# A change to a kernel

A Trainium2 kernel in raw Bass for eight cores. Each change is traced through the code before it is run; then its result is given, and at the end why.

## The inputs

The reference program's inputs, by name, type and shape, before any split over the cores:

~~~text
dense_ctx: float32 [1024, 16]
ids: int32 [1024, 39]
tbl_0: float32 [12500, 16]
tbl_1: float32 [125000, 16]
tbl_2: float32 [1250, 16]
tbl_3: float32 [1250, 16]
tbl_4: float32 [12500, 16]
tbl_5: float32 [1000, 16]
tbl_6: float32 [1250, 16]
tbl_7: float32 [12500, 16]
tbl_8: float32 [12500, 16]
tbl_9: float32 [125000, 16]
tbl_10: float32 [1250, 16]
tbl_11: float32 [12500, 16]
tbl_12: float32 [12500, 16]
tbl_13: float32 [125000, 16]
tbl_14: float32 [12500, 16]
tbl_15: float32 [1250, 16]
tbl_16: float32 [1250, 16]
tbl_17: float32 [1250, 16]
tbl_18: float32 [1000, 16]
tbl_19: float32 [1250, 16]
tbl_20: float32 [12500, 16]
tbl_21: float32 [12500, 16]
tbl_22: float32 [125000, 16]
tbl_23: float32 [125000, 16]
tbl_24: float32 [125000, 16]
tbl_25: float32 [1250, 16]
tbl_26: float32 [125000, 16]
tbl_27: float32 [125000, 16]
tbl_28: float32 [125000, 16]
tbl_29: float32 [1250, 16]
tbl_30: float32 [1250, 16]
tbl_31: float32 [1000, 16]
tbl_32: float32 [1250, 16]
tbl_33: float32 [125000, 16]
tbl_34: float32 [12500, 16]
tbl_35: float32 [1000, 16]
tbl_36: float32 [1250, 16]
tbl_37: float32 [12500, 16]
tbl_38: float32 [125000, 16]
W_top1: float32 [272, 512]
b_top1: float32 [512]
W_top2: float32 [512, 256]
b_top2: float32 [256]
W_top3: float32 [256, 1]
L0_rec_W0: float32 [1521, 128]
L0_rec_W1: float32 [4992, 128]
~~~

## The kernel

This version passes the check below. Parts that the changes do not touch are left out, as marked.

~~~python
import concourse.bass as bass
from concourse import mybir
from contextlib import ExitStack
import itertools
CORES = 8
BATCH, FIELDS, DIM, CIN = 1024 // CORES, 39, 16, 128
DENSE, HID1, HID2 = 16, 512, 256
P = 128
COLS = 512
CHUNK_B = COLS // DIM
CHUNKS = BATCH // CHUNK_B
BLOCKS = COLS // P
BLOCK_B = P // DIM
GW = FIELDS + 1
SPLIT = 3
NEAR_J = 10
NEAR_P = 125
NEAR_W = NEAR_J * DIM + 1
NEAR = 17
NEAR_PER_BANK = COLS // NEAR_W
NEAR_BANKS = -(-NEAR // NEAR_PER_BANK)
NEAR_PIECES = [(0, 4), (4, 12), (12, 17)]
NEAR_ROWS = P
SPREAD_BANK = 3
NEAR_RUNS = [(0, 1, 3), (1, 1, 3), (2, 1, 3), (3, 2, 3), (5, 1, 2)]
SUMMED_BANKS = (1, 2)
EARLY = 27
LATE = FIELDS - EARLY
EARLY_ROWS = SPLIT * EARLY
ALL_ROWS = SPLIT * FIELDS
REPS = 6
PRODUCTS = [(0, 1), (0, 2), (1, 2), (0, 3), (1, 3), (2, 3), (4, 5)]
FIRST, SECOND = 3, 4
TILES = FIRST + SECOND
EARLY_TILES = [(c, t) for c in range(CHUNKS) for t in range(FIRST)]
LATE_TILES = [(c, t) for c in range(CHUNKS) for t in range(FIRST, TILES)]
TILE_ORDER = EARLY_TILES + LATE_TILES
PROD_SLOTS = 16
REP_BANK = {(0, 0): 4, (0, 1): 5, (0, 2): 3, (1, 0): 2, (1, 1): 4, (1, 2): 5, (2, 0): 6, (2, 1): 7,
            (2, 2): 4, (3, 0): 5, (3, 1): 6, (3, 2): 7,
            (0, 3): 4, (0, 4): 5, (0, 5): 5, (1, 3): 6, (1, 4): 5, (1, 5): 5,
            (2, 3): 4, (2, 4): 5, (2, 5): 5, (3, 3): 6, (3, 4): 5, (3, 5): 5}
KEPT_ORDER = [(c, r) for c in range(CHUNKS) for r in range(FIRST)] + [(c, 4) for c in range(CHUNKS)]
REP_ORDER = [(0, 0), (0, 1), (0, 2), (1, 0), (1, 1), (1, 2), (2, 0), (2, 1), (2, 2), (3, 0), (3, 1), (3, 2)] + \
    [(c, r) for c in range(CHUNKS) for r in range(FIRST, REPS)]
GRAM_BANK = [[7, 0, 7, 0], [7, 1, 0, 7], [7, 2, 1, 0], [7, 3, 4, 6]]
WARM_START, WARM_SPREAD, WARM_NEAR, WARM_TURNED = 7, 1, 7, 3
LATE_A = 35
GROUPS = [(0, 9, 0, EARLY), (NEAR, EARLY, 0, EARLY), (9, 15, 0, EARLY), (15, NEAR, 0, EARLY),
          (EARLY, LATE_A, EARLY_ROWS, LATE), (LATE_A, FIELDS, EARLY_ROWS, LATE)]
SPLIT_STEPS = [(0, 0), (1, 0), (0, 1), (2, 0), (3, 0), (1, 1), (2, 1), (3, 1), (4, 0), (4, 1), (5, 0), (5, 1)]
EARLY_STEPS = 8
def part_row(field, part):
    return part * EARLY + field if field < EARLY else EARLY_ROWS + part * LATE + field - EARLY
def field_rows():
    points = list(itertools.product(range(3), repeat=3))
    at = {x: i for i, x in enumerate(points)}
    directions = [v for v in points if any(v) and next(c for c in v if c) == 1]
    quads, squared = [], set()
    for k, v in enumerate(directions):
        seen = set()
        for x in points:
            if x in seen:
                continue
            line = [tuple((a + t * b) % 3 for a, b in zip(x, v)) for t in range(3)]
            seen.update(line)
            a, b, c = (at[y] for y in line)
            quads.append((a, b, c, EARLY + k if k < LATE else a))
            if k >= LATE:
                squared.add(a)
    rest = [i for i in range(EARLY) if i not in squared]
    quads += [(a, a, b, b) for a, b in zip(rest[::2], rest[1::2])]
    quads += [(0, 0, 0, 0)] * (P - len(quads))
    pairs = [(a, b) for a in range(EARLY, FIELDS) for b in range(a, FIELDS)]
    pairs += [(EARLY, EARLY)] * (P - len(pairs))
    return [[q[r] for q in quads] for r in range(4)] + [[p[r] for p in pairs] for r in range(2)]
def tile_done(c, t):
    return TILE_ORDER.index((c, t)) + 1
def rep_done(c, r):
    return REP_ORDER.index((c, r)) + 1
def gram_done(c, q):
    return c * BLOCKS + q + 1
def build(nc, a, tables, out):
    fp32, fp32r, bf16, i32 = mybir.dt.float32, mybir.dt.float32r, mybir.dt.bfloat16, mybir.dt.int32
    ALU, ACT, AXIS = mybir.AluOpType, mybir.ActivationFunctionType, mybir.AxisListType
    M1, M2 = HID1 // P, HID2 // P
    ctx = ExitStack()
    with ctx:
        def sb(name, shape, dt=fp32):
            return ctx.enter_context(nc.sbuf_tensor(name, shape, dt))
        def sem(name):
            return ctx.enter_context(nc.semaphore(name))
        ids_sb = sb("ids_sb", [P, FIELDS], i32)
        ids_near = sb("ids_near", [P, NEAR])
        numbers_sb = sb("numbers_sb", [P, 1 + NEAR_J + NEAR])
        middle_sb, items_sb = numbers_sb[:, 0:1], numbers_sb[:, 1:1 + NEAR_J]
        near_ids = sb("near_ids_sb", [NEAR_ROWS, BATCH], i32)
        near_ids_parts = sb("near_ids_parts", [NEAR_ROWS, BATCH], bf16)
        near_ids_hi = sb("near_ids_hi", [NEAR_ROWS, BATCH], bf16)
        near_sel = sb("near_sel", [NEAR_ROWS, NEAR], bf16)
        table_load = sb("table_load", [1, 1])
        item = sb("item", [P, NEAR])
        item_mask = sb("item_mask", [P, NEAR, NEAR_J])
        emb = sb("emb", [P, FIELDS, DIM])
        parts = sb("parts", [P, DIM, ALL_ROWS], bf16)
        early_t = sb("early_t", [EARLY_ROWS, BATCH, DIM], bf16)
        all_t = sb("all_t", [ALL_ROWS, BATCH, DIM], bf16)
        kept = sb("kept", [P, CHUNKS, FIRST, COLS])
        masked = kept[:, 0:CHUNKS // 2, :, :].rearrange("p c r n -> p (c r n)")[:, 0:NEAR_BANKS * NEAR_PER_BANK * NEAR_J * DIM]\
# ... lines 110 to 121 left out
        distance = room[:, NEAR * NEAR_W:NEAR * (NEAR_W + BATCH)].rearrange("p (t b) -> p t b", b=BATCH)
# ... lines 123 to 128 left out
        id_f = sb("id_f", [P, P])
# ... lines 130 to 142 left out
        banks = ctx.enter_context(nc.psum_tensor("banks", [P, 8, COLS], fp32))
        def x1_t_ps(c, q):
            return banks[:, c, q * CIN:(q + 1) * CIN]
        def rep_ps(c, r):
            return banks[:, REP_BANK[c, r], :]
        EMB_T_CHUNKS = [(0, 3), (3, 4)]
        def emb_t_ps(i):
            c0, c1 = EMB_T_CHUNKS[i]
            return banks[:, 6 + i, 0:(c1 - c0) * BLOCKS * FIELDS].rearrange("p (c q m) -> p c q m", q=BLOCKS, m=FIELDS)
        def block_ps(c, q):
            return banks[:, GRAM_BANK[c][q], 0:BLOCK_B * GW]
        HALF_D = DIM // 2
        COPIED = [[slice(0, CHUNK_B), slice(CHUNK_B, 2 * CHUNK_B), slice(2 * CHUNK_B, BATCH)],
                  [slice(0, CHUNK_B), slice(CHUNK_B, BATCH)]]
        def parts_ps(g):
            return banks[:, 6 + g, :].bitcast(bf16).rearrange("p (d b) -> p d b", b=P)
        ids_wide = banks[:, SPREAD_BANK:, :].rearrange("p k n -> p (k n)")[:, 0:NEAR * BATCH]\
            .rearrange("p (t b) -> p t b", b=BATCH)
        SUMMED = slice(SUMMED_BANKS[0] * NEAR_PER_BANK, (SUMMED_BANKS[-1] + 1) * NEAR_PER_BANK)
        near_sum_ps = banks[:, 6, 0:len(SUMMED_BANKS) * NEAR_PER_BANK * DIM].rearrange("p (t d) -> p t d", d=DIM)
        def near_ps(bank, k):
            return banks[:, bank, 0:k * NEAR_W].rearrange("p (t w) -> p t w", w=NEAR_W)
        w0b_ps = [banks[:, 0, 0:COLS], banks[:, 1, 0:TILES * CIN - COLS]]
        w0_flat, w0a_flat, w0b_flat = (x[:, :, :].rearrange("p t o -> p (t o)") for x in (w0, w0a, w0b))
        W0_PIECES = [(0, COLS), (COLS, TILES * CIN)]
        z2_ps = banks[:, 4, 0:BATCH]
        def h1_ps(m):
            return banks[:, (0, 1, 2, 5)[m], 0:BATCH]
        def h2_ps(m):
            return banks[:, (3, 6)[m], 0:BATCH]
        y_ps = banks[0:1, 7, 0:BATCH]
        ids_loaded = sem("ids_loaded")
        near_ids_loaded, near_sel_ready = sem("near_ids_loaded"), sem("near_sel_ready")
        near_ids_rounded, near_ids_split = sem("near_ids_rounded"), sem("near_ids_split")
        ids_spread = sem("ids_spread")
        near_loaded = [sem(f"near_loaded{i}") for i in range(len(NEAR_PIECES))]
        numbers_loaded, table_loaded = sem("numbers_loaded"), sem("table_loaded")
        sel_loaded, id_loaded, mask_loaded = sem("sel_loaded"), sem("id_loaded"), sem("mask_loaded")
        w0_loaded, w1_loaded, top_loaded = sem("w0_loaded"), sem("w1_loaded"), sem("top_loaded")
        y_stored = sem("y_stored")
        early_gathered = sem("early_gathered")
        late_gathered = [sem(f"late_gathered{i}") for i in range(2)]
        ids_near_ready, warm_ready = sem("ids_near_ready"), sem("warm_ready")
        distance_ready, one_hot_ready = sem("distance_ready"), sem("one_hot_ready")
        near_picked = sem("near_picked")
        item_ready, item_mask_ready = sem("item_ready"), sem("item_mask_ready")
        masked_ready, near_done = sem("masked_ready"), sem("near_done")
        near_pe_summed = sem("near_pe_summed")
        near_copied = sem("near_copied")
        rounded, rest_split = sem("rounded"), sem("rest_split")
        sel_ready, id_ready, diag_ones = sem("sel_ready"), sem("id_ready"), sem("diag_ones")
        w0b_passed, w0_summed = sem("w0b_passed"), sem("w0_summed")
        parts_turned = sem("parts_turned")
        parts_t_ready = [sem(f"parts_t_ready{i}") for i in range(2)]
        parts_t_act_ready = [sem(f"parts_t_act_ready{i}") for i in range(2)]
# ... lines 198 to 206 left out
        def chunk_cols(parts_t, rows, c):
            return parts_t[0:rows, c * CHUNK_B:(c + 1) * CHUNK_B, :].rearrange("p b d -> p (b d)")
        def split_view(g):
            f0, f1, base, width = GROUPS[g]
            at = f0 if f0 < EARLY else f0 - EARLY
            part = [parts[:, :, base + s * width + at:base + s * width + at + f1 - f0] for s in range(SPLIT)]
            return emb[:, f0:f1, :].rearrange("p f d -> p d f"), part
        def kept_rep(c, r):
            return kept[:, c, r, :] if r < FIRST else kept_late[:, c, :]
        def prod_of(c, t):
            return prod[:, TILE_ORDER.index((c, t)) % PROD_SLOTS, :]
        def wait_kept(engine, c, r):
            engine.wait_ge(kept_ready, KEPT_ORDER.index((c, r)) + 1)
        def wait_product(engine, c, t):
            engine.wait_ge(prod_ready, tile_done(c, t))
        block = ctx.enter_context(nc.Block())
        @block.sync
        def _(sp):
            sp.dma_start(ids_sb[:, :], a["ids"]).then_inc(ids_loaded, 16)
            sp.dma_start(near_ids[:, :], a["near_ids"]).then_inc(near_ids_loaded, 16)
            sp.dma_start(numbers_sb[:, :], a["numbers"]).then_inc(numbers_loaded, 16)
            for i, (f0, f1) in enumerate(NEAR_PIECES):
                sp.dma_start(near_sb[:, f0:f1, :], a["near"][:, f0:f1, :]).then_inc(near_loaded[i], 16)
            sp.dma_start(id_f[:, :], a["ident"]).then_inc(id_loaded, 16)
            sp.dma_start(sel_f[:, :], a["sel"]).then_inc(sel_loaded, 16)
            sp.dma_start(w0a[:, :, :], a["w0a"]).then_inc(w0_loaded, 16)
            sp.dma_start(w0b[:, :, :], a["w0b"]).then_inc(w0_loaded, 16)
            sp.dma_start(mask[:, :], a["block_mask"]).then_inc(mask_loaded, 16)
            sp.wait_ge(early_gathered, 16 * (EARLY - NEAR))
            sp.wait_ge(late_gathered[0], 16 * (LATE_A - EARLY))
            sp.wait_ge(late_gathered[1], 16 * (FIELDS - LATE_A))
            sp.dma_start(w1_sb[:, :, :], a["w1"]).then_inc(w1_loaded, 16)
            sp.dma_start(wt1_z[:, :, :], a["wt1"][0:2 * P, :].rearrange("(k p) n -> p k n", p=P)).then_inc(top_loaded, 16)
            sp.dma_start(wt1_d[:, :], a["wt1"][2 * P:2 * P + DENSE, :]).then_inc(top_loaded, 16)
            sp.dma_start(dense_sb[:, :], a["dense_t"]).then_inc(top_loaded, 16)
            sp.dma_start(wt2_sb[:, :, :], a["wt2"].rearrange("(k p) n -> p k n", p=P)).then_inc(top_loaded, 16)
            sp.dma_start(b1_sb[:, :], a["b1"]).then_inc(top_loaded, 16)
            sp.dma_start(b2_sb[:, :], a["b2"]).then_inc(top_loaded, 16)
            sp.dma_start(wt3_sb[:, :], a["wt3"]).then_inc(top_loaded, 16)
            sp.wait_ge(y_ready, 1)
            sp.dma_start(out.rearrange("b a -> a b"), y_sb[:, :]).then_inc(y_stored, 16)
            sp.wait_ge(y_stored, 16)
        @block.gpsimd
        def _(pool):
            pool.wait_ge(ids_loaded, 16)
            for f in range(NEAR, FIELDS):
                pool.indirect_dma_start(emb[:, f, :], None, tables[f - NEAR],
                                        bass.IndirectOffsetOnAxis(ap=ids_sb[:, f:f + 1], axis=0)
                                        ).then_inc(early_gathered if f < EARLY else late_gathered[0 if f < LATE_A else 1], 16)
            pool.wait_ge(mask_loaded, 16)
            for c in range(CHUNKS):
                nc.gpsimd.tensor_copy(emb_diag[:, c, :, :, FIELDS],
                                      mask[:, None, :].broadcast_to([P, BLOCKS, BLOCK_B])).then_inc(diag_ones, 1)
            for c in range(CHUNKS):
                pool.wait_ge(emb_t_copied, 1 if c < EMB_T_CHUNKS[0][1] else 2)
                nc.gpsimd.tensor_tensor(emb_diag[:, c, :, :, 0:FIELDS],
                                        emb_t[:, c, :, None, :].broadcast_to([P, BLOCKS, BLOCK_B, FIELDS]),
                                        mask[:, None, :, None].broadcast_to([P, BLOCKS, BLOCK_B, FIELDS]),
                                        ALU.mult).then_inc(diag_ready, 1)
        @block.vector
        def _(dve):
            def multiply(c, t):
                r, s = PRODUCTS[t]
                n = TILE_ORDER.index((c, t))
                wait_kept(dve, c, r)
                if (c, s) in KEPT_ORDER:
                    wait_kept(dve, c, s)
                else:
                    dve.wait_ge(rep_ready, rep_done(c, s))
                if n >= PROD_SLOTS:
                    dve.wait_ge(tile_added, n - PROD_SLOTS + 1)
                nc.vector.tensor_tensor(prod_of(c, t), kept_rep(c, r), rep_ps(c, s), ALU.mult).then_inc(prod_ready, 1)
            def rest(g, step):
                e, part = split_view(g)
                dve.wait_ge(rounded, SPLIT_STEPS.index((g, step)) + 1)
                dst = e if step == 0 else part[2]
                nc.vector.tensor_tensor(dst, e, part[step], ALU.subtract).then_inc(rest_split, 1)
            def parts_copy(turn, piece, rows, dst):
                dve.wait_ge(parts_turned, 2 * turn + 2)
                b = COPIED[turn][piece]
                nc.vector.tensor_copy(dst[:, b, HALF_D:DIM],
                                      parts_ps(1)[0:rows, :, b].rearrange("p d b -> p b d")).then_inc(parts_t_ready[turn], 1)
            def near_hot(i):
                f0, f1 = NEAR_PIECES[i]
                dve.wait_ge(distance_ready, i + 1)
                nc.vector.tensor_scalar(one_hot[:, f0:f1, :], distance[:, f0:f1, :], NEAR_J / 2, None,
                                        ALU.is_lt).then_inc(one_hot_ready, 1)
            def near_item(n):
                bank0, count, k = NEAR_RUNS[n]
                f0, f1 = bank0 * NEAR_PER_BANK, bank0 * NEAR_PER_BANK + count * k
                first_rows = banks[:, bank0:bank0 + count, 0:k * NEAR_W].rearrange(
                    "p a (t w) -> p a t w", w=NEAR_W)[:, :, :, NEAR_W - 1]
                dve.wait_ge(near_picked, bank0 + count)
                nc.vector.tensor_tensor(item[:, f0:f1].rearrange("p (a t) -> p a t", t=k),
                                        ids_near[:, f0:f1].rearrange("p (a t) -> p a t", t=k), first_rows,
                                        ALU.subtract).then_inc(item_ready, 1)
            def near_item_mask(n):
                bank0, count, k = NEAR_RUNS[n]
                f0, f1 = bank0 * NEAR_PER_BANK, bank0 * NEAR_PER_BANK + count * k
                dve.wait_ge(item_ready, n + 1)
                nc.vector.tensor_tensor(item_mask[:, f0:f1, :],
                                        item[:, f0:f1, None].broadcast_to([P, f1 - f0, NEAR_J]),
                                        items_sb[:, None, :].broadcast_to([P, f1 - f0, NEAR_J]),
                                        ALU.is_equal).then_inc(item_mask_ready, 1)
            def near_mask(n, bank):
                k, b0 = NEAR_RUNS[n][2], bank * NEAR_PER_BANK
                rows = near_ps(bank, k)[:, :, 0:NEAR_J * DIM].rearrange("p t (j d) -> p t j d", d=DIM)
                dve.wait_ge(item_mask_ready, n + 1)
                nc.vector.tensor_tensor(masked[:, bank, 0:k, :, :], rows,
                                        item_mask[:, b0:b0 + k, :, None].broadcast_to([P, k, NEAR_J, DIM]),
                                        ALU.mult).then_inc(masked_ready, 1)
            def near_sum(n, bank):
                k, b0 = NEAR_RUNS[n][2], bank * NEAR_PER_BANK
                dve.wait_ge(masked_ready, bank + 1)
                nc.vector.tensor_reduce(emb[:, b0:b0 + k, :],
                                        masked[:, bank, 0:k, :, :].rearrange("p t j d -> p t d j"),
                                        AXIS.X, ALU.add).then_inc(near_done, 1)
            nc.vector.memset(warm[:, :], 0.0).then_inc(warm_ready, 1)
            dve.wait_ge(ids_loaded, 16)
            nc.vector.tensor_copy(ids_near[:, :], ids_sb[:, 0:NEAR]).then_inc(ids_near_ready, 1)
            dve.wait_ge(near_ids_loaded, 16)
            nc.vector.tensor_copy(near_ids_hi[:, :], near_ids[:, :]).then_inc(near_ids_rounded, 1)
            nc.vector.tensor_copy(near_ids_parts[:, :], near_ids[:, :]).then_inc(near_ids_split, 1)
            dve.wait_ge(near_ids_rounded, 1)
            dve.wait_ge(near_ids_split, 1)
            nc.vector.tensor_tensor(near_ids_parts[32:64, :], near_ids[32:64, :], near_ids_hi[32:64, :],
                                    ALU.subtract).then_inc(near_ids_split, 1)
            dve.wait_ge(numbers_loaded, 16)
            nc.vector.tensor_copy(near_sel[:, :], numbers_sb[0:NEAR_ROWS, 1 + NEAR_J:]).then_inc(near_sel_ready, 1)
            dve.wait_ge(ids_near_ready, 1)
            near_hot(0)
            near_hot(1)
            near_item(0)
            near_item_mask(0)
            near_mask(0, 0)
            near_item(1)
            near_hot(2)
            near_item_mask(1)
            near_item(2)
            near_item_mask(2)
            near_sum(0, 0)
            near_mask(1, 1)
            near_mask(2, 2)
            near_item(3)
            near_item_mask(3)
            near_mask(3, 3)
            near_mask(3, 4)
            near_item(4)
            near_item_mask(4)
            near_sum(3, 3)
            near_mask(4, 5)
            near_sum(3, 4)
            rest(0, 0)
            near_sum(4, 5)
            dve.wait_ge(early_gathered, 16 * (EARLY - NEAR))
            rest(1, 0)
            rest(0, 1)
            rest(2, 0)
            rest(3, 0)
            rest(1, 1)
            rest(2, 1)
            rest(3, 1)
            dve.wait_ge(w0_loaded, 32)
            for i, (k0, k1) in enumerate(W0_PIECES):
                dve.wait_ge(w0b_passed, i + 1)
                nc.vector.tensor_tensor(w0_flat[:, k0:k1], w0a_flat[:, k0:k1], w0b_ps[i], ALU.add).then_inc(w0_summed, 1)
            parts_copy(0, 0, EARLY_ROWS, early_t)
            parts_copy(0, 1, EARLY_ROWS, early_t)
            multiply(0, 0)
            parts_copy(0, 2, EARLY_ROWS, early_t)
            multiply(0, 1)
            multiply(0, 2)
            for c in range(1, CHUNKS - 1):
                for t in range(FIRST):
                    multiply(c, t)
            dve.wait_ge(late_gathered[0], 16 * (LATE_A - EARLY))
            rest(4, 0)
            multiply(3, 0)
            rest(4, 1)
            multiply(3, 1)
            multiply(3, 2)
            dve.wait_ge(late_gathered[1], 16 * (FIELDS - LATE_A))
            rest(5, 0)
            rest(5, 1)
            parts_copy(1, 0, ALL_ROWS, all_t)
            parts_copy(1, 1, ALL_ROWS, all_t)
            for c in range(CHUNKS):
                for t in range(FIRST, TILES):
                    multiply(c, t)
            for m in range(1, M1, 2):
                dve.wait_ge(h1_summed, m + 1)
                nc.vector.tensor_scalar(h1[:, m, :], h1_ps(m), b1_sb[:, m:m + 1], 0.0, ALU.add, ALU.max).then_inc(h1_dve, 1)
            dve.wait_ge(h2_summed, 2)
            nc.vector.tensor_scalar(h2[:, 1, :], h2_ps(1), b2_sb[:, 1:2], 0.0, ALU.add, ALU.max).then_inc(h2_dve, 1)
        @block.scalar
        def _(act):
            def keep(c, r):
                act.wait_ge(rep_ready, rep_done(c, r))
                nc.scalar.copy(kept_rep(c, r), rep_ps(c, r)).then_inc(kept_ready, 1)
            def round_parts(g, step):
                e, part = split_view(g)
                if step:
                    act.wait_ge(rest_split, SPLIT_STEPS.index((g, 0)) + 1)
                nc.scalar.copy(part[step], e).then_inc(rounded, 1)
            def parts_copy(turn, piece, rows, dst):
                act.wait_ge(parts_turned, 2 * turn + 1)
                b = COPIED[turn][piece]
                nc.scalar.copy(dst[:, b, 0:HALF_D],
                               parts_ps(0)[0:rows, :, b].rearrange("p d b -> p b d")).then_inc(parts_t_act_ready[turn], 1)
            def x1_t_copy(c):
                act.wait_ge(tile_added, tile_done(c, TILES - 1))
                nc.scalar.copy(x1_t[:, c, :, :].rearrange("p q o -> p (q o)"), banks[:, c, :]).then_inc(x1_t_copied, 1)
            def emb_t_copy(i):
                c0, c1 = EMB_T_CHUNKS[i]
                act.wait_ge(emb_turned, i + 1)
                nc.scalar.copy(emb_t[:, c0:c1, :, :], emb_t_ps(i)).then_inc(emb_t_copied, 1)
            def gram_copy(c, q):
                act.wait_ge(gram_ready, c * BLOCKS + q + 1)
                b0 = c * CHUNK_B + q * BLOCK_B
                nc.scalar.copy(gram[:, :, b0:b0 + BLOCK_B],
                               block_ps(c, q).rearrange("p (b m) -> p m b", m=GW)).then_inc(gram_copied, 1)
            act.wait_ge(warm_ready, 1)
            nc.scalar.activation(table_load[:, :], warm[0:1, 0:1], ACT.Abs).then_inc(table_loaded, 1)
            act.wait_ge(numbers_loaded, 16)
            for i, (f0, f1) in enumerate(NEAR_PIECES):
                act.wait_ge(ids_spread, f1)
                nc.scalar.activation(distance[:, f0:f1, :], ids_wide[:, f0:f1, :], ACT.Abs,
                                     bias=middle_sb).then_inc(distance_ready, 1)
            act.wait_ge(sel_loaded, 16)
            nc.scalar.copy(sel[:, :], sel_f[:, :]).then_inc(sel_ready, 1)
            act.wait_ge(id_loaded, 16)
            nc.scalar.copy(id_b[:, :], id_f[:, :]).then_inc(id_ready, 1)
            act.wait_ge(near_pe_summed, 1)
            nc.scalar.copy(emb[:, SUMMED, :], near_sum_ps).then_inc(near_copied, 1)
            act.wait_ge(near_copied, 1)
            act.wait_ge(near_done, 1)
            round_parts(0, 0)
            act.wait_ge(early_gathered, 16 * (EARLY - NEAR))
            round_parts(1, 0)
            round_parts(0, 1)
            act.wait_ge(near_done, 3)
            round_parts(2, 0)
            act.wait_ge(near_done, NEAR_BANKS - len(SUMMED_BANKS))
            round_parts(3, 0)
            round_parts(1, 1)
            round_parts(2, 1)
            round_parts(3, 1)
            parts_copy(0, 0, EARLY_ROWS, early_t)
            keep(0, 0)
            keep(0, 1)
            parts_copy(0, 1, EARLY_ROWS, early_t)
            keep(0, 2)
            parts_copy(0, 2, EARLY_ROWS, early_t)
            for c in range(1, CHUNKS - 1):
                for r in range(FIRST):
                    keep(c, r)
            act.wait_ge(late_gathered[0], 16 * (LATE_A - EARLY))
            round_parts(4, 0)
            keep(3, 0)
            keep(3, 1)
            round_parts(4, 1)
            keep(3, 2)
            act.wait_ge(late_gathered[1], 16 * (FIELDS - LATE_A))
            round_parts(5, 0)
            round_parts(5, 1)
            parts_copy(1, 0, ALL_ROWS, all_t)
            parts_copy(1, 1, ALL_ROWS, all_t)
            keep(0, 4)
            emb_t_copy(0)
            emb_t_copy(1)
            keep(1, 4)
# ... lines 478 to 489 left out
            for q in range(BLOCKS):
                gram_copy(3, q)
            act.wait_ge(z2_ready, 1)
            nc.scalar.copy(z2[:, :], z2_ps).then_inc(z2_copied, 1)
            for m in range(0, M1, 2):
                act.wait_ge(h1_summed, m + 1)
                nc.scalar.activation(h1[:, m, :], h1_ps(m), ACT.Relu, bias=b1_sb[:, m:m + 1]).then_inc(h1_act, 1)
            act.wait_ge(h2_summed, 1)
            nc.scalar.activation(h2[:, 0, :], h2_ps(0), ACT.Relu, bias=b2_sb[:, 0:1]).then_inc(h2_act, 1)
            act.wait_ge(y_summed, 1)
            nc.scalar.copy(y_sb[:, :], y_ps).then_inc(y_ready, 1)
        @block.tensor
        def _(pe):
            def turn_parts(turn, rows):
                for g in range(2):
                    for d in range(HALF_D):
                        mm = nc.tensor.transpose(parts_ps(g)[0:rows, d, :], parts[:, g * HALF_D + d, 0:rows], id_b[:, :])
                    mm.then_inc(parts_turned, 1)
            def rep_consumed(c, r):
                if (c, r) in KEPT_ORDER:
                    wait_kept(pe, c, r)
                last = [t for t in range(TILES) if PRODUCTS[t][1] == r]
                if last:
                    wait_product(pe, c, last[-1])
            def replicate(c, r):
                earlier = [x for x in REP_ORDER[:REP_ORDER.index((c, r))] if REP_BANK[x] == REP_BANK[c, r]]
                if earlier:
                    rep_consumed(*earlier[-1])
                src, rows = (early_t, EARLY_ROWS) if r < FIRST else (all_t, ALL_ROWS)
                nc.tensor.matmul(rep_ps(c, r), sel[0:rows, r * P:(r + 1) * P], chunk_cols(src, rows, c),
                                 start=True, stop=True).then_inc(rep_ready, 1)
            def add_tile(c, t):
                pe.wait_ge(w0_summed, len(W0_PIECES))
                wait_product(pe, c, t)
                if t == 0:
                    for x in [x for x in REP_ORDER if REP_BANK[x] == c]:
                        rep_consumed(*x)
                for q in range(BLOCKS):
                    mm = nc.tensor.matmul(x1_t_ps(c, q), prod_of(c, t)[:, q * P:(q + 1) * P], w0[:, t, :],
                                          start=(t == 0 and q == 0), stop=(t == TILES - 1 and q == BLOCKS - 1))
                mm.then_inc(tile_added, 1)
            def turn_emb(i):
                c0, c1 = EMB_T_CHUNKS[i]
                for c in range(c0, c1):
                    for q in range(BLOCKS):
                        mm = nc.tensor.matmul(emb_t_ps(i)[:, c - c0, q, :],
                                              chunk_cols(all_t, ALL_ROWS, c)[:, q * P:(q + 1) * P],
                                              sel[:, REPS * P:REPS * P + FIELDS], start=True, stop=True)
                mm.then_inc(emb_turned, 1)
            def gram_block(c, q):
                pe.wait_ge(x1_t_copied, c + 1)
# ... lines 541 to 549 left out
                nc.tensor.matmul(block_ps(c, q), x1_t[:, c, q, :],
                                 emb_diag[:, c, q, :, :].rearrange("p b m -> p (b m)"),
                                 start=True, stop=True).then_inc(gram_ready, 1)
            def dense_part(m):
                nc.tensor.matmul(h1_ps(m), wt1_d[:, m * P:(m + 1) * P], dense_sb[:, :], start=True, stop=False)
            def keep_warm(bank, count):
                for _ in range(count):
                    nc.tensor.matmul(banks[:, bank, :], warm[:, 0:P], warm[:, :], start=True, stop=True)
            pe.wait_ge(warm_ready, 1)
            keep_warm(0, WARM_START)
            pe.wait_ge(near_ids_split, 2)
            pe.wait_ge(near_sel_ready, 1)
            for f in range(NEAR):
                nc.tensor.matmul(ids_wide[:, f, :], near_sel[:, f:f + 1].broadcast_to([NEAR_ROWS, P]), near_ids_parts[:, :],
                                 start=True, stop=True).then_inc(ids_spread, 1)
            keep_warm(0, WARM_SPREAD)
            for i, (f0, f1) in enumerate(NEAR_PIECES):
                pe.wait_ge(near_loaded[i], 16)
                pe.wait_ge(one_hot_ready, i + 1)
                for f in range(f0, f1):
                    bank, t = divmod(f, NEAR_PER_BANK)
                    mm = nc.tensor.matmul(banks[:, bank, t * NEAR_W:(t + 1) * NEAR_W], one_hot[:, f, :], near_sb[:, f, :],
                                          start=True, stop=True)
                    if f + 1 == NEAR or (f + 1) % NEAR_PER_BANK == 0:
                        mm.then_inc(near_picked, 1)
            pe.wait_ge(id_loaded, 16)
            pe.wait_ge(masked_ready, SUMMED_BANKS[-1] + 1)
            for j in range(NEAR_J):
                mm = nc.tensor.matmul(near_sum_ps, id_f[:, :], masked[:, SUMMED_BANKS[0]:SUMMED_BANKS[-1] + 1, :, j, :]
                                      .rearrange("p k t d -> p (k t) d"), start=(j == 0), stop=(j == NEAR_J - 1))
            mm.then_inc(near_pe_summed, 1)
            pe.wait_ge(w0_loaded, 32)
            for i, (k0, k1) in enumerate(W0_PIECES):
                nc.tensor.matmul(w0b_ps[i], id_f[:, :], w0b_flat[:, k0:k1], start=True, stop=True).then_inc(w0b_passed, 1)
            keep_warm(7, WARM_NEAR)
            pe.wait_ge(id_ready, 1)
            pe.wait_ge(rest_split, EARLY_STEPS)
            turn_parts(0, EARLY_ROWS)
            pe.wait_ge(sel_ready, 1)
            keep_warm(2, WARM_TURNED)
            pe.wait_ge(parts_t_ready[0], 1)
# ... lines 591 to 615 left out
            add_tile(2, 2)
            pe.wait_ge(rest_split, len(SPLIT_STEPS))
            wait_product(pe, 3, 2)
            turn_parts(1, ALL_ROWS)
# ... lines 620 to 663 left out
            for m in range(M2):
                for j in range(M1):
                    if m == 0:
                        pe.wait_ge(h1_dve if j % 2 else h1_act, j // 2 + 1)
                    mm = nc.tensor.matmul(h2_ps(m), wt2_sb[:, j, m * P:(m + 1) * P], h1[:, j, :],
                                          start=(j == 0), stop=(j == M1 - 1))
                mm.then_inc(h2_summed, 1)
            for j in range(M2):
                pe.wait_ge(h2_dve if j else h2_act, 1)
                mm = nc.tensor.matmul(y_ps, wt3_sb[:, j:j + 1], h2[:, j, :], start=(j == 0), stop=(j == M2 - 1))
            mm.then_inc(y_summed, 1)
def pair_rows(np, rows):
    none = FIELDS * FIELDS
    return_ab, return_ba = np.full((P, TILES), none), np.full((P, TILES), none)
# ... lines 678 to 689 left out
def kernel(**inputs):
# ... lines 691 to 698 left out
    ids = np.ascontiguousarray(inputs["ids"][:, order])
    near = np.zeros((P, NEAR, NEAR_W), np.float32)
    for t, f in enumerate(near_fields):
        padded = np.concatenate([inputs[f"tbl_{f}"], np.zeros((NEAR_P * NEAR_J - sizes[f], DIM), np.float32)])
        near[0:NEAR_P, t, 0:NEAR_J * DIM] = padded.reshape(NEAR_P, NEAR_J * DIM)
    near[:, :, NEAR_W - 1] = NEAR_J * np.arange(P, dtype=np.float32)[:, None]
    near_field = np.zeros((P, NEAR), np.float32)
    for f in range(NEAR):
        near_field[[f, 32 + f], f] = 1.0
    middle = -(NEAR_J * np.arange(P, dtype=np.float32)[:, None] + (NEAR_J - 1) / 2).astype(np.float32)
    rows = field_rows()
    sel = np.zeros((ALL_ROWS, REPS * P + FIELDS), np.float32)
    for part in range(SPLIT):
        for r in range(REPS):
            for i in range(P):
# ... lines 714 to 719 left out
    w0 = inputs["L0_rec_W0"].reshape(FIELDS, FIELDS, CIN)[order][:, order].reshape(FIELDS * FIELDS, CIN)
    w0 = np.concatenate([w0, np.zeros((1, CIN), np.float32)])
    ab, ba = pair_rows(np, rows)
    w1 = inputs["L0_rec_W1"].reshape(FIELDS, CIN, CIN)[order]
    shared = {
        "near": near,
        "numbers": np.concatenate([middle, np.tile(np.arange(NEAR_J, dtype=np.float32), (P, 1)),
                                   near_field], axis=1),
        **{f"tbl_{f}": np.ascontiguousarray(inputs[f"tbl_{f}"]) for f in order[NEAR:]},
        "sel": sel, "ident": np.eye(P, dtype=np.float32), "block_mask": block_mask,
        "w0a": w0[ab], "w0b": w0[ba],
        "w1": np.ascontiguousarray(w1.transpose(1, 0, 2)),
        "wt1": np.ascontiguousarray(inputs["W_top1"]),
        "b1": np.ascontiguousarray(inputs["b_top1"].reshape(-1, P).T),
        "wt2": np.ascontiguousarray(inputs["W_top2"]),
        "b2": np.ascontiguousarray(inputs["b_top2"].reshape(-1, P).T),
        "wt3": np.ascontiguousarray(inputs["W_top3"].reshape(-1, P).T),
    }
    maps = []
    for core in range(CORES):
        own = slice(core * BATCH, (core + 1) * BATCH)
        near_ids = np.zeros((NEAR_ROWS, BATCH), ids.dtype)
        near_ids[0:NEAR] = near_ids[32:32 + NEAR] = ids[own, 0:NEAR].T
        maps.append({**shared, "ids": np.ascontiguousarray(ids[own]),
                     "near_ids": near_ids,
                     "dense_t": np.ascontiguousarray(inputs["dense_ctx"][own].T)})
    ap = {n: nc.dram_tensor(n, x.shape, mybir.dt.from_np(x.dtype), kind="ExternalInput").ap()
          for n, x in maps[0].items()}
    out = nc.dram_tensor("y", (BATCH, 1), mybir.dt.float32, kind="ExternalOutput").ap()
    build(nc, ap, [ap[f"tbl_{f}"] for f in order[NEAR:]], out)
    results = run_bass_kernel_spmd(nc, maps, core_ids=list(range(CORES))).results
    return np.concatenate([r["y"] for r in results], axis=0)
~~~

## The check

Each version is built for the chip and then run in the instruction-level simulator with its race detector on. The run must end, and the outputs must be finite and agree with the reference within bounds. A version can fail by a data race, a semaphore race, a deadlock, NaN or inf, wrong values, a read of memory that it has not written, or a refusal by the build. The simulator fills memory that was never written with NaN and refuses most reads of bytes that still belong to an earlier tile.

## Change 1, to the kernel above

~~~diff
--- before.py
+++ after.py
@@ -19,11 +19,8 @@
 NEAR = 17
 NEAR_PER_BANK = COLS // NEAR_W
 NEAR_BANKS = -(-NEAR // NEAR_PER_BANK)
-NEAR_PIECES = [(0, 4), (4, 12), (12, 17)]
-NEAR_ROWS = P
-SPREAD_BANK = 3
-NEAR_RUNS = [(0, 1, 3), (1, 1, 3), (2, 1, 3), (3, 2, 3), (5, 1, 2)]
-SUMMED_BANKS = (1, 2)
+NEAR_PIECES = [(0, 3), (3, 9), (9, 17)]
+NEAR_RUNS = [(0, 1, 3), (1, 2, 3), (3, 2, 3), (5, 1, 2)]
 EARLY = 27
 LATE = FIELDS - EARLY
 EARLY_ROWS = SPLIT * EARLY
@@ -44,12 +41,12 @@
 REP_ORDER = [(0, 0), (0, 1), (0, 2), (1, 0), (1, 1), (1, 2), (2, 0), (2, 1), (2, 2), (3, 0), (3, 1), (3, 2)] + \
     [(c, r) for c in range(CHUNKS) for r in range(FIRST, REPS)]
 GRAM_BANK = [[7, 0, 7, 0], [7, 1, 0, 7], [7, 2, 1, 0], [7, 3, 4, 6]]
-WARM_START, WARM_SPREAD, WARM_NEAR, WARM_TURNED = 7, 1, 7, 3
+WARM_NEAR, WARM_TURNED = 7, 3
 LATE_A = 35
-GROUPS = [(0, 9, 0, EARLY), (NEAR, EARLY, 0, EARLY), (9, 15, 0, EARLY), (15, NEAR, 0, EARLY),
+GROUPS = [(0, 9, 0, EARLY), (NEAR, EARLY, 0, EARLY), (9, NEAR, 0, EARLY),
           (EARLY, LATE_A, EARLY_ROWS, LATE), (LATE_A, FIELDS, EARLY_ROWS, LATE)]
-SPLIT_STEPS = [(0, 0), (1, 0), (0, 1), (2, 0), (3, 0), (1, 1), (2, 1), (3, 1), (4, 0), (4, 1), (5, 0), (5, 1)]
-EARLY_STEPS = 8
+SPLIT_STEPS = [(g, step) for g in range(len(GROUPS)) for step in range(2)]
+EARLY_STEPS = 6
 def part_row(field, part):
     return part * EARLY + field if field < EARLY else EARLY_ROWS + part * LATE + field - EARLY
 def field_rows():
@@ -81,7 +78,7 @@
 def gram_done(c, q):
     return c * BLOCKS + q + 1
 def build(nc, a, tables, out):
-    fp32, fp32r, bf16, i32 = mybir.dt.float32, mybir.dt.float32r, mybir.dt.bfloat16, mybir.dt.int32
+    fp32, bf16, i32, i16 = mybir.dt.float32, mybir.dt.bfloat16, mybir.dt.int32, mybir.dt.int16
     ALU, ACT, AXIS = mybir.AluOpType, mybir.ActivationFunctionType, mybir.AxisListType
     M1, M2 = HID1 // P, HID2 // P
     ctx = ExitStack()
@@ -92,12 +89,9 @@
             return ctx.enter_context(nc.semaphore(name))
         ids_sb = sb("ids_sb", [P, FIELDS], i32)
         ids_near = sb("ids_near", [P, NEAR])
-        numbers_sb = sb("numbers_sb", [P, 1 + NEAR_J + NEAR])
+        numbers_sb = sb("numbers_sb", [P, 1 + NEAR_J])
         middle_sb, items_sb = numbers_sb[:, 0:1], numbers_sb[:, 1:1 + NEAR_J]
-        near_ids = sb("near_ids_sb", [NEAR_ROWS, BATCH], i32)
-        near_ids_parts = sb("near_ids_parts", [NEAR_ROWS, BATCH], bf16)
-        near_ids_hi = sb("near_ids_hi", [NEAR_ROWS, BATCH], bf16)
-        near_sel = sb("near_sel", [NEAR_ROWS, NEAR], bf16)
+        wide_ids = sb("wide_ids_sb", [P, NEAR, BATCH], i16)
         table_load = sb("table_load", [1, 1])
         item = sb("item", [P, NEAR])
         item_mask = sb("item_mask", [P, NEAR, NEAR_J])
@@ -156,10 +150,6 @@
                   [slice(0, CHUNK_B), slice(CHUNK_B, BATCH)]]
         def parts_ps(g):
             return banks[:, 6 + g, :].bitcast(bf16).rearrange("p (d b) -> p d b", b=P)
-        ids_wide = banks[:, SPREAD_BANK:, :].rearrange("p k n -> p (k n)")[:, 0:NEAR * BATCH]\
-            .rearrange("p (t b) -> p t b", b=BATCH)
-        SUMMED = slice(SUMMED_BANKS[0] * NEAR_PER_BANK, (SUMMED_BANKS[-1] + 1) * NEAR_PER_BANK)
-        near_sum_ps = banks[:, 6, 0:len(SUMMED_BANKS) * NEAR_PER_BANK * DIM].rearrange("p (t d) -> p t d", d=DIM)
         def near_ps(bank, k):
             return banks[:, bank, 0:k * NEAR_W].rearrange("p (t w) -> p t w", w=NEAR_W)
         w0b_ps = [banks[:, 0, 0:COLS], banks[:, 1, 0:TILES * CIN - COLS]]
@@ -172,9 +162,7 @@
             return banks[:, (3, 6)[m], 0:BATCH]
         y_ps = banks[0:1, 7, 0:BATCH]
         ids_loaded = sem("ids_loaded")
-        near_ids_loaded, near_sel_ready = sem("near_ids_loaded"), sem("near_sel_ready")
-        near_ids_rounded, near_ids_split = sem("near_ids_rounded"), sem("near_ids_split")
-        ids_spread = sem("ids_spread")
+        wide_ids_loaded = sem("wide_ids_loaded")
         near_loaded = [sem(f"near_loaded{i}") for i in range(len(NEAR_PIECES))]
         numbers_loaded, table_loaded = sem("numbers_loaded"), sem("table_loaded")
         sel_loaded, id_loaded, mask_loaded = sem("sel_loaded"), sem("id_loaded"), sem("mask_loaded")
@@ -187,8 +175,6 @@
         near_picked = sem("near_picked")
         item_ready, item_mask_ready = sem("item_ready"), sem("item_mask_ready")
         masked_ready, near_done = sem("masked_ready"), sem("near_done")
-        near_pe_summed = sem("near_pe_summed")
-        near_copied = sem("near_copied")
         rounded, rest_split = sem("rounded"), sem("rest_split")
         sel_ready, id_ready, diag_ones = sem("sel_ready"), sem("id_ready"), sem("diag_ones")
         w0b_passed, w0_summed = sem("w0b_passed"), sem("w0_summed")
@@ -223,7 +209,7 @@
         @block.sync
         def _(sp):
             sp.dma_start(ids_sb[:, :], a["ids"]).then_inc(ids_loaded, 16)
-            sp.dma_start(near_ids[:, :], a["near_ids"]).then_inc(near_ids_loaded, 16)
+            sp.dma_start(wide_ids[:, :, :], a["wide_ids"]).then_inc(wide_ids_loaded, 16)
             sp.dma_start(numbers_sb[:, :], a["numbers"]).then_inc(numbers_loaded, 16)
             for i, (f0, f1) in enumerate(NEAR_PIECES):
                 sp.dma_start(near_sb[:, f0:f1, :], a["near"][:, f0:f1, :]).then_inc(near_loaded[i], 16)
@@ -324,48 +310,38 @@
             nc.vector.memset(warm[:, :], 0.0).then_inc(warm_ready, 1)
             dve.wait_ge(ids_loaded, 16)
             nc.vector.tensor_copy(ids_near[:, :], ids_sb[:, 0:NEAR]).then_inc(ids_near_ready, 1)
-            dve.wait_ge(near_ids_loaded, 16)
-            nc.vector.tensor_copy(near_ids_hi[:, :], near_ids[:, :]).then_inc(near_ids_rounded, 1)
-            nc.vector.tensor_copy(near_ids_parts[:, :], near_ids[:, :]).then_inc(near_ids_split, 1)
-            dve.wait_ge(near_ids_rounded, 1)
-            dve.wait_ge(near_ids_split, 1)
-            nc.vector.tensor_tensor(near_ids_parts[32:64, :], near_ids[32:64, :], near_ids_hi[32:64, :],
-                                    ALU.subtract).then_inc(near_ids_split, 1)
             dve.wait_ge(numbers_loaded, 16)
-            nc.vector.tensor_copy(near_sel[:, :], numbers_sb[0:NEAR_ROWS, 1 + NEAR_J:]).then_inc(near_sel_ready, 1)
             dve.wait_ge(ids_near_ready, 1)
             near_hot(0)
             near_hot(1)
+            near_hot(2)
             near_item(0)
             near_item_mask(0)
             near_mask(0, 0)
+            near_sum(0, 0)
             near_item(1)
-            near_hot(2)
             near_item_mask(1)
+            near_mask(1, 1)
+            near_mask(1, 2)
+            near_sum(1, 1)
+            near_sum(1, 2)
             near_item(2)
             near_item_mask(2)
-            near_sum(0, 0)
-            near_mask(1, 1)
-            near_mask(2, 2)
+            near_mask(2, 3)
+            near_mask(2, 4)
             near_item(3)
             near_item_mask(3)
-            near_mask(3, 3)
-            near_mask(3, 4)
-            near_item(4)
-            near_item_mask(4)
-            near_sum(3, 3)
-            near_mask(4, 5)
-            near_sum(3, 4)
+            near_mask(3, 5)
             rest(0, 0)
-            near_sum(4, 5)
+            near_sum(2, 3)
+            near_sum(2, 4)
+            rest(0, 1)
+            near_sum(3, 5)
             dve.wait_ge(early_gathered, 16 * (EARLY - NEAR))
             rest(1, 0)
-            rest(0, 1)
+            rest(1, 1)
             rest(2, 0)
-            rest(3, 0)
-            rest(1, 1)
             rest(2, 1)
-            rest(3, 1)
             dve.wait_ge(w0_loaded, 32)
             for i, (k0, k1) in enumerate(W0_PIECES):
                 dve.wait_ge(w0b_passed, i + 1)
@@ -380,14 +356,14 @@
                 for t in range(FIRST):
                     multiply(c, t)
             dve.wait_ge(late_gathered[0], 16 * (LATE_A - EARLY))
-            rest(4, 0)
+            rest(3, 0)
             multiply(3, 0)
-            rest(4, 1)
+            rest(3, 1)
             multiply(3, 1)
             multiply(3, 2)
             dve.wait_ge(late_gathered[1], 16 * (FIELDS - LATE_A))
-            rest(5, 0)
-            rest(5, 1)
+            rest(4, 0)
+            rest(4, 1)
             parts_copy(1, 0, ALL_ROWS, all_t)
             parts_copy(1, 1, ALL_ROWS, all_t)
             for c in range(CHUNKS):
@@ -428,29 +404,23 @@
             act.wait_ge(warm_ready, 1)
             nc.scalar.activation(table_load[:, :], warm[0:1, 0:1], ACT.Abs).then_inc(table_loaded, 1)
             act.wait_ge(numbers_loaded, 16)
-            for i, (f0, f1) in enumerate(NEAR_PIECES):
-                act.wait_ge(ids_spread, f1)
-                nc.scalar.activation(distance[:, f0:f1, :], ids_wide[:, f0:f1, :], ACT.Abs,
+            act.wait_ge(wide_ids_loaded, 16)
+            for f0, f1 in NEAR_PIECES:
+                nc.scalar.activation(distance[:, f0:f1, :], wide_ids[:, f0:f1, :], ACT.Abs,
                                      bias=middle_sb).then_inc(distance_ready, 1)
             act.wait_ge(sel_loaded, 16)
             nc.scalar.copy(sel[:, :], sel_f[:, :]).then_inc(sel_ready, 1)
             act.wait_ge(id_loaded, 16)
             nc.scalar.copy(id_b[:, :], id_f[:, :]).then_inc(id_ready, 1)
-            act.wait_ge(near_pe_summed, 1)
-            nc.scalar.copy(emb[:, SUMMED, :], near_sum_ps).then_inc(near_copied, 1)
-            act.wait_ge(near_copied, 1)
-            act.wait_ge(near_done, 1)
+            act.wait_ge(near_done, 3)
             round_parts(0, 0)
+            round_parts(0, 1)
             act.wait_ge(early_gathered, 16 * (EARLY - NEAR))
             round_parts(1, 0)
-            round_parts(0, 1)
-            act.wait_ge(near_done, 3)
+            round_parts(1, 1)
+            act.wait_ge(near_done, NEAR_BANKS)
             round_parts(2, 0)
-            act.wait_ge(near_done, NEAR_BANKS - len(SUMMED_BANKS))
-            round_parts(3, 0)
-            round_parts(1, 1)
             round_parts(2, 1)
-            round_parts(3, 1)
             parts_copy(0, 0, EARLY_ROWS, early_t)
             keep(0, 0)
             keep(0, 1)
@@ -461,14 +431,14 @@
                 for r in range(FIRST):
                     keep(c, r)
             act.wait_ge(late_gathered[0], 16 * (LATE_A - EARLY))
-            round_parts(4, 0)
+            round_parts(3, 0)
             keep(3, 0)
             keep(3, 1)
-            round_parts(4, 1)
+            round_parts(3, 1)
             keep(3, 2)
             act.wait_ge(late_gathered[1], 16 * (FIELDS - LATE_A))
-            round_parts(5, 0)
-            round_parts(5, 1)
+            round_parts(4, 0)
+            round_parts(4, 1)
             parts_copy(1, 0, ALL_ROWS, all_t)
             parts_copy(1, 1, ALL_ROWS, all_t)
             keep(0, 4)
@@ -555,14 +525,6 @@
             def keep_warm(bank, count):
                 for _ in range(count):
                     nc.tensor.matmul(banks[:, bank, :], warm[:, 0:P], warm[:, :], start=True, stop=True)
-            pe.wait_ge(warm_ready, 1)
-            keep_warm(0, WARM_START)
-            pe.wait_ge(near_ids_split, 2)
-            pe.wait_ge(near_sel_ready, 1)
-            for f in range(NEAR):
-                nc.tensor.matmul(ids_wide[:, f, :], near_sel[:, f:f + 1].broadcast_to([NEAR_ROWS, P]), near_ids_parts[:, :],
-                                 start=True, stop=True).then_inc(ids_spread, 1)
-            keep_warm(0, WARM_SPREAD)
             for i, (f0, f1) in enumerate(NEAR_PIECES):
                 pe.wait_ge(near_loaded[i], 16)
                 pe.wait_ge(one_hot_ready, i + 1)
@@ -573,14 +535,10 @@
                     if f + 1 == NEAR or (f + 1) % NEAR_PER_BANK == 0:
                         mm.then_inc(near_picked, 1)
             pe.wait_ge(id_loaded, 16)
-            pe.wait_ge(masked_ready, SUMMED_BANKS[-1] + 1)
-            for j in range(NEAR_J):
-                mm = nc.tensor.matmul(near_sum_ps, id_f[:, :], masked[:, SUMMED_BANKS[0]:SUMMED_BANKS[-1] + 1, :, j, :]
-                                      .rearrange("p k t d -> p (k t) d"), start=(j == 0), stop=(j == NEAR_J - 1))
-            mm.then_inc(near_pe_summed, 1)
             pe.wait_ge(w0_loaded, 32)
             for i, (k0, k1) in enumerate(W0_PIECES):
                 nc.tensor.matmul(w0b_ps[i], id_f[:, :], w0b_flat[:, k0:k1], start=True, stop=True).then_inc(w0b_passed, 1)
+            pe.wait_ge(warm_ready, 1)
             keep_warm(7, WARM_NEAR)
             pe.wait_ge(id_ready, 1)
             pe.wait_ge(rest_split, EARLY_STEPS)
@@ -702,9 +660,6 @@
         padded = np.concatenate([inputs[f"tbl_{f}"], np.zeros((NEAR_P * NEAR_J - sizes[f], DIM), np.float32)])
         near[0:NEAR_P, t, 0:NEAR_J * DIM] = padded.reshape(NEAR_P, NEAR_J * DIM)
     near[:, :, NEAR_W - 1] = NEAR_J * np.arange(P, dtype=np.float32)[:, None]
-    near_field = np.zeros((P, NEAR), np.float32)
-    for f in range(NEAR):
-        near_field[[f, 32 + f], f] = 1.0
     middle = -(NEAR_J * np.arange(P, dtype=np.float32)[:, None] + (NEAR_J - 1) / 2).astype(np.float32)
     rows = field_rows()
     sel = np.zeros((ALL_ROWS, REPS * P + FIELDS), np.float32)
@@ -723,8 +678,7 @@
     w1 = inputs["L0_rec_W1"].reshape(FIELDS, CIN, CIN)[order]
     shared = {
         "near": near,
-        "numbers": np.concatenate([middle, np.tile(np.arange(NEAR_J, dtype=np.float32), (P, 1)),
-                                   near_field], axis=1),
+        "numbers": np.concatenate([middle, np.tile(np.arange(NEAR_J, dtype=np.float32), (P, 1))], axis=1),
         **{f"tbl_{f}": np.ascontiguousarray(inputs[f"tbl_{f}"]) for f in order[NEAR:]},
         "sel": sel, "ident": np.eye(P, dtype=np.float32), "block_mask": block_mask,
         "w0a": w0[ab], "w0b": w0[ba],
@@ -738,10 +692,9 @@
     maps = []
     for core in range(CORES):
         own = slice(core * BATCH, (core + 1) * BATCH)
-        near_ids = np.zeros((NEAR_ROWS, BATCH), ids.dtype)
-        near_ids[0:NEAR] = near_ids[32:32 + NEAR] = ids[own, 0:NEAR].T
+        low = np.ascontiguousarray(ids[own, 0:NEAR].T).view(np.int16)[:, 0::2]
         maps.append({**shared, "ids": np.ascontiguousarray(ids[own]),
-                     "near_ids": near_ids,
+                     "wide_ids": np.ascontiguousarray(np.broadcast_to(low, (P, NEAR, BATCH))),
                      "dense_t": np.ascontiguousarray(inputs["dense_ctx"][own].T)})
     ap = {n: nc.dram_tensor(n, x.shape, mybir.dt.from_np(x.dtype), kind="ExternalInput").ap()
           for n, x in maps[0].items()}
~~~

### Trace

1. The hunks, in order.
   - Constants: `NEAR_PIECES` becomes (0,3),(3,9),(9,17). `NEAR_RUNS` becomes four runs. `NEAR_ROWS`, `SPREAD_BANK`, `SUMMED_BANKS`, `WARM_START` and `WARM_SPREAD` go.
   - `GROUPS` shrinks to five, `SPLIT_STEPS` to ten in plain order, `EARLY_STEPS` to 6.
   - Names: `fp32r` goes and `i16` comes.
   - SBUF: `numbers_sb` loses 17 columns, four `near_ids`/`near_sel` buffers go, and `wide_ids` [128,17,128] int16 comes.
   - PSUM views `ids_wide` and `near_sum_ps` go, as do their semaphores. `wide_ids_loaded` comes.
   - SP: one DMA is replaced.
   - DVE: the id split goes, the near sequence is reordered, and all six banks are summed on DVE; `rest` is renumbered.
   - ACT: the distance reads `wide_ids`, the near-sum copy goes, and waits and rounds are renumbered.
   - PE: the opening warm-up, the spread and the near-sum block go. `pe.wait_ge(warm_ready, 1)` moves.
   - Host: `near_field` and `near_ids` go, and `wide_ids` is made.

2. Constants. `NEAR_W` = 161, so `NEAR_PER_BANK` = 3 and `NEAR_BANKS` = 6. Runs (0,1,3),(1,2,3),(3,2,3),(5,1,2) cover fields 0-2, 3-8, 9-14 and 15-16, which is all 17. The groups cover 0-8, 17-26, 9-16, 27-34 and 35-38, which is all 39. No gap appears.

3. Does any printed line still use a removed name? The printed after-code has no `fp32r`, `SUMMED`, `ids_wide` or `near_sel`. Uses inside the omitted ranges cannot be read, so nothing is rested on them. SBUF growth is 17·128·2 = 4352 bytes, against 512+256+256+34+68 = 1126 removed, so about 3.2 KB per partition. The total cannot be formed.

4. Who writes `wide_ids` before its first read? SP runs `sp.dma_start(wide_ids[:, :, :], a["wide_ids"]).then_inc(wide_ids_loaded, 16)`, and ACT waits `act.wait_ge(wide_ids_loaded, 16)` before the first activation that reads `wide_ids`. The shapes agree at [128,17,128]. The host takes the low 16-bit half of each id. The picker's range is at most 125·10 = 1250, which fits in int16. ACT reads SBUF int16 and computes in fp32, and `middle_sb` is ordered by `numbers_loaded`. A host view of 4-byte ids with `[:, 0::2]` gives 128 columns, consistent with `ids_sb` being int32. The new source is written in time.

5. One-hot and picks. ACT increments `distance_ready` to 1, 2, 3; `near_hot(0..2)` waits for each and raises `one_hot_ready` to 3. PE waits 1, 2, 3 and picks fields 0-2, 3-8, 9-16. `near_picked` rises after fields 2, 5, 8, 11, 14 and 16, hence to 6. `near_item` waits 1, 3, 5, 6, in run order. All three `near_hot` calls now precede `near_item(0)` and none of them depends on the picks, so no cycle forms here.

6. DVE masks and sums. `masked_ready` rises for banks 0, 1, 2, 3, 4, 5 in that order. `near_sum(n, bank)` waits `bank + 1`, so each sum sees its own mask. `near_done` follows the same bank order: 3 means banks 0-2, fields 0-8, which is group 0; 6 means all of group 2. `item_mask_ready` waits n+1 agree with the run order as well.

7. Rounding handshake: can `rest(0, 1)` placed before `near_sum(3, 5)` hang? It needs `rounded` at 2. ACT reaches `round_parts(0, 0)` after `near_done` 3, then `round_parts(0, 1)` after `rest_split` 1, given by `rest(0, 0)`. ACT does not need bank 5 for these, so DVE goes on. Group 1 follows `early_gathered`, and group 2 waits `near_done` 6, which DVE gives before its first `rest(2, 0)`. Steps 5 and 6 lift `rest_split` to 6 for PE's `EARLY_STEPS`. The late groups end at 10 = `len(SPLIT_STEPS)`. This closes with matching counts.

8. PE's opening. The picks read no warm buffer. `keep_warm(7, WARM_NEAR)` follows `pe.wait_ge(warm_ready, 1)`, so `warm` is written first. Bank 7 has no near reader. `keep_warm(2, ...)` comes after `pe.wait_ge(rest_split, EARLY_STEPS)`, and the DVE reads of bank 2 are earlier on the strict-FIFO DVE queue and are passed through `masked_ready` waits by the sums. That reuse is ordered.

9. The removed near-sum block took `pe.wait_ge(masked_ready, SUMMED_BANKS[-1] + 1)` with it, a wait for 3. Which later PE writes relied on it? The next writes are `nc.tensor.matmul(w0b_ps[i], id_f[:, :], w0b_flat[:, k0:k1], ...)`, and `w0b_ps = [banks[:, 0, 0:COLS], banks[:, 1, 0:TILES * CIN - COLS]]`. With 7·128 = 896 columns, they write bank 0 columns 0-511 and bank 1 columns 0-383, `start=True`, on all 128 partitions.

10. What reads those banks? `near_item(0)` reads column 160 of each slot in bank 0; `near_mask(0, 0)` reads bank 0 columns 0-482 apart from those row columns; `near_item(1)` and `near_mask(1, 1)` read bank 1. All are DVE reads, and the bytes overlap the matmul outputs.

11. Is there some other edge from those reads to the matmuls? The PE waits before the matmuls are now `near_loaded[0..2]`, `one_hot_ready` 1-3, `id_loaded` 16 and `w0_loaded` 32. The loads come from SP DMAs that wait on no DVE work. The last DVE edge is `one_hot_ready` 3, raised by `near_hot(2)`, which stands before `near_item(0)` on DVE. It therefore proves nothing about bank 0 or bank 1 reads. `near_picked` runs the opposite way, from PE to DVE. In the prior code the wait for `masked_ready` 3 implied that masks of banks 0, 1 and 2 had completed; no replacement appears.

12. Middle trip: PE finishes bank 5 and issues the bank 0 matmul as soon as the weights are loaded. DVE may at that time be in `near_sum(0, 0)`, with `near_mask(1, 1)` still ahead, and the bank 1 matmul then replaces picked rows it needs. If the loads are late, the reads may finish first, but only by timing. The Trainium skill's PSUM page says TensorE and VectorE on the same bank and quadrant at once collide, and asks for semaphore guards by bank. The later `dve.wait_ge(w0b_passed, i + 1)` guards only the sum that consumes the result.

13. The remaining places. The w0 sum's own reads are ordered by `w0b_passed`. Later reuse of banks 0 and 1 by `add_tile` waits `w0_summed` 2. `masked` overlaying `kept` is cleared by the sums before `rest_split` 6 lets PE turn the parts that feed `keep`. No second fault shows in the printed lines.

14. Weighing. The counts, new operand and handshakes close. The unordered pair is DVE's reads of banks 0 and 1 against the `w0b_ps` matmuls, absent an ordering edge on every schedule, whether or not values are spoiled on a given timing. With the race detector on, the forecast is a data race there; wrong values would be a secondary effect.

Verdict before the run: it fails with a data race (chance of passing: 4 in 100).

### Result

The version failed with a data race.

~~~text
PsumBankConflict: PSUM bank conflict (core 0): PE WRITE(banks) and the earlier DVE READ(banks) both use PSUM bank 0, partitions 0-31, and nothing orders them: the earlier instruction is DVE instruction #8 and engine PE is only synchronized with DVE instructions through #5.
Prior Instruction I-177 : DVE TensorTensor wait:S[item_mask_ready]>=1 out=[dt.float32@kept_set:[[6144, 128], [1, 480]]] in=[dt.float32@banks_set:[[4096, 128], [161, 3], [1, 160]], dt.float32@item_mask_set:[[170, 128], [1, 30], [0, 16]]] op=AluOpType.mult  update:S[masked_ready]++1
Current Instruction I-508 :  PE Matmult wait:S[w0_loaded]>=32 out=[dt.float32@banks_set:[[4096, 128], [1, 512]]] in=[dt.float32@w0b_sb_set:[[896, 128], [1, 512]], dt.float32@id_f_set:[[128, 128], [1, 128]]] start_tensor_calc=True stop_tensor_calc=True tile_size=(128, 128) tile_position=(0, 0)  update:S[w0b_passed]++1
~~~

## Trying a fix

Steps 9 to 12 found this fault: DVE #8, I-177, is `near_mask(0, 0)` reading bank 0, and I-508 is the first `w0b_ps` matmul. `near_hot(2)` is #5. PE needs `masked_ready` at 2, which covers the DVE reads of both overwritten banks.

~~~diff
--- before.py
+++ after.py
@@ -536,4 +536,5 @@
                         mm.then_inc(near_picked, 1)
             pe.wait_ge(id_loaded, 16)
+            pe.wait_ge(masked_ready, 2)
             pe.wait_ge(w0_loaded, 32)
             for i, (k0, k1) in enumerate(W0_PIECES):
~~~

`masked_ready` reaches 2 at `near_mask(1, 1)`, after both item reads and both mask reads of banks 0 and 1. All picks precede the wait, so DVE can reach it without a later PE step. Bank 2 and higher are reused after `rest_split` 6, which follows all masks and sums. No buffer or increment is added. What remains is a fault hidden behind the first, perhaps in an overlay whose lines are left out. Chance of passing: 91 in 100.

The patched version passed the check.

The run confirms that the wait for 2 removes the reported conflict and that no other fault shows; the patched version was not run on a chip. The patch cures the fault, since both banks' reads now precede the matmuls. It is a little wider than the pair needs: the bank 0 matmul needs a count of 1, yet waits for the bank 1 mask too.

## Why change 1 failed

The rule is that accesses of TensorE and another engine to the same PSUM bank and quadrant must be ordered; it comes from the Trainium skill's PSUM page. Here the matmuls must come after the DVE reads, because they replace the picked rows that those reads need. The deleted wait for `masked_ready` 3 did this before the change. By that page, accesses that overlap in time raise the error on hardware and mostly spoil the read; if PE is merely earlier, picked rows are overwritten before DVE reads them.

The trace in hindsight. The forecast of a data race was right. Steps 9 to 11 decided it and hold.

The recounts agree: 4352 against 1126 bytes, 896 columns as 512 and 384, picks at 1, 3, 5, 6, and ten split steps.

Step 12 followed the bank 1 pair; the message names bank 0, which steps 9 and 10 also cover. Step 3 left the SBUF total and any hidden use of removed names open; the patched version was built and passed the check, which settles both. Step 13 found no second fault, and the pass of the patched version agrees.

To carry over. When a block is removed from an engine, list the waits that go with it and check whether any later access on that engine, to a PSUM bank or to another buffer, relied on them to be ordered against another engine's accesses.
